# A change to a kernel

A Trainium2 kernel in Tile. Each change is traced through the code before it is run; then its result is given, and at the end why.

## The inputs

From the reference program:

~~~python
kernel_name = 'mk_rec_standalone_d1_rec_5d73a8'
def setup_inputs(seed: int = 0):
    np.random.seed(seed)
    _w = jnp.asarray
    def _rec_inputs():
        import jax
        import jax.numpy as jnp
        _rk = jax.random.key(seed)
        r_feat = -0.000292821 + 1.00034 * jax.random.normal(jax.random.fold_in(_rk, 1), (16384, 256), jnp.float32)
        r_bids = jax.random.randint(jax.random.fold_in(_rk, 2), (16384,), 0, 8, jnp.int32)
        return r_feat, r_bids
    r_feat, r_bids = _rec_inputs()
    def _L0_rec_setup():
        import jax, jax.numpy as jnp
        import numpy as np
        B = 8
        LMAX = 3072
        IN_DIM = 256
        RED = 8
        EPS = 1e-05
        NEG = -1000000000.0
        key = jax.random.key(seed)
        ks = jax.random.split(key, 8)
        N = 16384
        d = IN_DIM
        dqk = d // RED
        feat = jax.random.normal(ks[0], (N, d), jnp.float32)
        bids = jnp.sort(jax.random.randint(ks[1], (N,), 0, B)).astype(jnp.int32)
        s = 1.0 / np.sqrt(d)
        Wq = jax.random.normal(ks[2], (d, dqk), jnp.float32) * s
        Wk = jax.random.normal(ks[3], (d, dqk), jnp.float32) * s
        Wv = jax.random.normal(ks[4], (d, d), jnp.float32) * s
        Wt = jax.random.normal(ks[5], (d, d), jnp.float32) * s
        gamma = jnp.ones((d,), jnp.float32)
        beta = jnp.zeros((d,), jnp.float32)
        return {'feat': feat, 'bids': bids, 'Wq': Wq, 'Wk': Wk, 'Wv': Wv, 'Wt': Wt, 'gamma': gamma, 'beta': beta}
    _L0_rec_all = _L0_rec_setup()
    _L0_rec_in = {k: v for k, v in _L0_rec_all.items() if k in ('Wq', 'Wk', 'Wv', 'Wt', 'gamma', 'beta', )}
    del _L0_rec_all
    return {
        "r_feat": r_feat,
        "r_bids": r_bids,
        "L0_rec_Wq": _L0_rec_in["Wq"],
        "L0_rec_Wk": _L0_rec_in["Wk"],
        "L0_rec_Wv": _L0_rec_in["Wv"],
        "L0_rec_Wt": _L0_rec_in["Wt"],
        "L0_rec_gamma": _L0_rec_in["gamma"],
        "L0_rec_beta": _L0_rec_in["beta"],
    }
~~~

## The kernel

This version passes the check below. Parts that the changes do not touch are left out, as marked.

~~~python
from contextlib import ExitStack
import concourse.bass as bass
import concourse.tile as tile
from concourse import mybir
from concourse.bass import ds, ts
from concourse.masks import make_identity
from concourse._compat import with_exitstack
F32 = mybir.dt.float32
I32 = mybir.dt.int32
BF16 = mybir.dt.bfloat16
F16 = mybir.dt.float16
F8 = mybir.dt.float8e4
# ... lines 13 to 17 left out
P = 128
NB = 8
# ... lines 20 to 23 left out
CT = CH // P
CAP = (LMAX // CH + 1) * CH
FT = 6
FW = FT * P
LT = 3
# ... lines 29 to 43 left out
):
    nc = tc.nc
    N, D = feat.shape
    DQ = wq.shape[1]
    J = N // P
    DH = D // P
    assert J == P and N == P * J and DH == 2 and DQ == 32
    const = ctx.enter_context(tc.tile_pool(name="const", bufs=1))
    dram = ctx.enter_context(tc.tile_pool(name="dram", bufs=1, space=DRAM))
    FB = 19
    TR = -(-(N + NB + CH) // (P * FB)) * P * FB
    t_rows = dram.tile([TR, D], F32, name="t_rows")
    x_rows = dram.tile([TR, D], F32, name="x_rows")
    ident = const.tile([P, P], F32, name="ident")
    make_identity(nc, ident)
    ones = const.tile([P, P], F32, name="ones")
# ... lines 60 to 64 left out
    eps_t = const.tile([P, 1], F32, name="eps_t")
    nc.vector.memset(eps_t, EPS)
    ridx = const.tile([P, J], I32, name="ridx")
    with ExitStack() as att:
        keep = att.enter_context(tc.tile_pool(name="keep", bufs=1))
        n_bc = keep.tile([P, NB], F32, name="n_bc")
# ... lines 71 to 75 left out
        with ExitStack() as prep:
            pp = prep.enter_context(tc.tile_pool(name="prep", bufs=1))
            pps = prep.enter_context(tc.tile_pool(name="prep_ps", bufs=1, space=PSUM))
# ... lines 79 to 104 left out
            irow = pp.tile([P, P], F32, name="irow")
            iota_f(irow, [[1, P]], 0, 0, [P, P], "irow_i")
            pcol = pp.tile([P, 1], F32, name="pcol")
# ... lines 108 to 116 left out
            for m in range(DH):
                ps = pps.tile([P, D], F32, tag="w", name=f"ps_wvT{m}")
# ... lines 119 to 121 left out
            for h in range(DH):
                ps = pps.tile([P, D], F32, tag="w", name=f"ps_wvt{h}")
# ... lines 124 to 156 left out
            sel = pp.tile([NB, P], F32, name="sel")
# ... lines 158 to 190 left out
            def tmp(name):
                return pp.tile([P, J], F32, name=name)
            pos = tmp("pos")
            of_segment(pos, st_bc)
            nc.vector.tensor_sub(pos, tok, pos)
            below, above, neg, same = tmp("below"), tmp("above"), tmp("neg"), tmp("same")
# ... lines 197 to 215 left out
            cbeg = pp.tile([P, NB], F32, name="cbeg")
# ... lines 217 to 227 left out
            gbase = pp.tile([P, NB], F32, name="gbase")
# ... lines 229 to 254 left out
            for side, (a, c) in enumerate(((0, -LMAX), (LMAX - 1, -1))):
                at, at2 = tmp(f"at{side}"), tmp(f"at2{side}")
# ... lines 257 to 268 left out
            zrow = pp.tile([P, NB], F32, name="zrow")
# ... lines 270 to 284 left out
        seg = att.enter_context(tc.tile_pool(name="seg", bufs=1))
# ... lines 286 to 291 left out
        acc = seg.tile([P, CT, D], F32, name="acc")
        den = seg.tile([P, CT], F32, name="den")
        nmax = seg.tile([P, CT], F32, name="nmax")
        for b in range(NB):
# ... lines 296 to 349 left out
            with tc.tile_pool(name=f"psB{b}", bufs=2, space=PSUM) as psB:
                with tc.For_i(0, n_chunks) as qc:
# ... lines 352 to 355 left out
                    with tc.For_i(0, n_chunks) as kc:
                        for t in range(CT):
                            one = slice(t, t + 1)
# ... lines 359 to 379 left out
                            po = psB.tile([P, D], F32, tag="po", name=f"po{b}")
# ... lines 381 to 401 left out
    GT = 8
    fin = ctx.enter_context(tc.tile_pool(name="fin", bufs=1))
    io = ctx.enter_context(tc.tile_pool(name="io", bufs=3))
# ... lines 405 to 434 left out
    for g in range(J // GT):
        nc.vector.tensor_tensor(tt[g], tt[g], over_tokens(stat["mean"]), ALU.subtract)
        sq = io.tile([P, GT, D], F32, tag="y", name=f"sq{g}")
# ... lines 438 to 442 left out
    nc.vector.tensor_mul(stat["scale"], stat["scale"], gamma_bc)
# ... lines 444 to 449 left out
        nc.vector.tensor_tensor(y, tt[g], over_tokens(stat["scale"]), ALU.mult)
# ... lines 451 to 453 left out
ENGINES = ("PE", "ACT", "DVE", "POOL", "SP")
RINGS = {"POOL": 48, "SP": 40, "ACT": 16}
class Op:
    __slots__ = (
        "n", "eng", "emit", "dma", "when", "seq", "waits", "needed", "bit", "val",
        "know", "slot", "loose", "carrier", "quiet",
    )
class Program:
    def __init__(self, nc):
# ... lines 463 to 473 left out
        self.loose, self.done = nc.alloc_semaphore("of_rows"), nc.alloc_semaphore("groups_done")
# ... lines 475 to 477 left out
    def box(self, ap):
        name = ap.tensor.name
        pat = [tuple(x) for x in ap.ap]
        if name not in self.where:
            lo = ap.offset
            hi = lo + sum((n - 1) * s for s, n in pat) + 1
# ... lines 484 to 501 left out
    def op(self, eng, emit, reads=(), writes=(), dma=False, after=(), loose=False, quiet=False):
        o = Op()
        o.n = len(self.ops)
        o.eng, o.emit, o.dma, o.when = eng, emit, dma, self.when
# ... lines 506 to 538 left out
    def settle(self, o, deps):
        eng = o.eng
# ... lines 541 to 569 left out
        clock, mask = base
        clock = dict(clock)
        waits = []
        for d in sorted(dma_want, key=lambda x: -x.n):
            if not mask >> d.bit & 1:
                waits.append(d)
                mask |= 1 << d.bit
                clock, mask = self.merge((clock, mask), d.know)
        for e, (s, d) in sorted(want.items(), key=lambda x: -x[1][1].n):
            if clock.get(e, 0) < s:
                waits.append(d)
                clock[e] = s
                clock, mask = self.merge((clock, mask), d.know)
# ... lines 583 to 597 left out
    def register(self, eng, e, ap, hi, lo=0):
        def emit(x):
            self.regs[(eng, e)] = x.value_load(ap, min_val=lo, max_val=hi)
        self.op(eng, emit, [ap], [], quiet=True)
# ... lines 602 to 604 left out
        self.op(eng, emit, quiet=True)
    def values_of_waits(self):
# ... lines 607 to 627 left out
        done, at = set(), {e: 0 for e in ENGINES}
        moved = True
        while moved:
            moved = False
            for e, ops in order.items():
                while at[e] < len(ops) and all(d.carrier in done for d in ops[at[e]].waits):
# ... lines 634 to 636 left out
        for e, ops in order.items():
            assert at[e] == len(ops), (e, at[e], len(ops), [(d.eng, d.n) for d in ops[at[e]].waits])
        return order
    def run(self):
        nc = self.nc
        order = self.values_of_waits()
        sems = {e: nc.alloc_semaphore(f"at_{e}") for e in ENGINES}
# ... lines 644 to 648 left out
        held = [loose, *sems.values(), *(s for ring in rings.values() for s in ring)]
# ... lines 650 to 662 left out
        def stream(eng):
            ops = order[eng]
            def go(e):
                k = 0
                while k < len(ops):
# ... lines 668 to 672 left out
                    end = k
# ... lines 674 to 684 left out
            block.tensor(stream("PE"))
# ... lines 686 to 689 left out
        self.pg, self.when = pg, when
    def __enter__(self):
        self.old, self.pg.when = self.pg.when, self.when
    def __exit__(self, *_):
        self.pg.when = self.old
class Fast(Program):
    def given(self, e, k):
        return _Given(self, (e, k))
    def mm(self, out, lhsT, rhs, start=True, stop=True):
        return self.op(
            "PE", lambda e: e.matmul(out, lhsT, rhs, start=start, stop=stop, skip_group_check=True),
            [lhsT, rhs], [out],
        )
    def tr(self, out, in_, ident):
        return self.op("PE", lambda e: e.transpose(out, in_, ident), [in_, ident], [out])
    def act(self, out, in_, func, bias=0.0, scale=1.0):
        more = [x for x in (bias, scale) if not isinstance(x, (int, float))]
        return self.op(
            "ACT", lambda e: e.activation(out, in_, func, bias=bias, scale=scale), [in_, *more], [out]
        )
    def copy(self, eng, out, in_):
        if eng == "ACT":
            return self.op("ACT", lambda e: e.copy(out, in_), [in_], [out])
        return self.op(eng, lambda e: e.tensor_copy(out, in_), [in_], [out])
    def tt(self, out, a, b, op, eng="DVE"):
        return self.op(eng, lambda e: e.tensor_tensor(out, a, b, op), [a, b], [out])
    def ts(self, out, a, s1, op0, s2=None, op1=ALU.bypass, accum=None, eng="DVE"):
        more = [x for x in (s1, s2) if x is not None and not isinstance(x, (int, float))]
        outs = [out] if accum is None else [out, accum]
        return self.op(
            eng,
            lambda e: e.tensor_scalar(
                out, a, s1, s2, op0, op1, accum_out=accum, **({"saturate": False} if out.dtype == F8 else {})
            )
            if accum is not None
            else e.tensor_scalar(out, a, s1, s2, op0, op1),
            [a, *more], outs,
        )
# ... lines 728 to 737 left out
    def red(self, out, in_, op=ALU.add):
        return self.op("DVE", lambda e: e.tensor_reduce(out, in_, AX.X, op), [in_], [out])
    def scan(self, out, a, b):
        return self.op(
            "DVE", lambda e: e.tensor_tensor_scan(out, a, b, 0.0, ALU.mult, ALU.add), [a, b], [out]
# ... lines 743 to 747 left out
    def set(self, eng, out, value):
        return self.op(eng, lambda e: e.memset(out, value), [], [out])
# ... lines 750 to 757 left out
    def dma(self, queue, out, in_, after=()):
        return self.op(queue, lambda e: e.dma_start(out, in_), [in_], [out], dma=True, after=after)
    def gather(self, out, table, ind, n, track=True):
        return self.op(
            "POOL",
            lambda e: e.indirect_dma_start(
                out=out, out_offset=None, in_=table,
                in_offset=bass.IndirectOffsetOnAxis(ap=ind, axis=0), bounds_check=n - 1, oob_is_err=False,
            ),
            [ind, table] if track else [ind], [out], dma=True,
        )
    def put(self, table, ind, src, n):
        return self.op(
            "POOL",
            lambda e: e.indirect_dma_start(
                out=table, out_offset=bass.IndirectOffsetOnAxis(ap=ind, axis=0), in_=src,
                in_offset=None, bounds_check=n - 1, oob_is_err=False,
            ),
            [ind, src], [], dma=True, loose=True,
        )
def fast_path(nc, feat, bids, wq, wk, wv, wt, gamma, beta, out, bad):
    N, D = feat.shape
    DQ = wq.shape[1]
    J = N // P
    DH = D // P
    assert J == P and N == P * J and DH == 2 and DQ == 32
    GT = 8
# ... lines 785 to 790 stand in the diff
    room = ExitStack()
    start = nc._sbuf_addr_for_side("left")
    start += -start % 64
    end = start
    plan = []
    def at(name, shape, dtype, off):
        h = nc.alloc_sbuf_tensor_at(name, shape, dtype, offset=off)
        pg.place(h, "SB", off, mybir.dt.size(dtype))
        return h
    def new(name, shape, dtype=F32):
        nonlocal end
        size = mybir.dt.size(dtype)
        for d in shape[1:]:
            size *= d
        plan.append((name, shape, dtype, end))
# ... lines 806 to 820 stand in the diff
    q[1], k[1] = new("q1", [P, FT * P]), new("k1", [P, 2, P])
    pa[1] = new("pa1", [P, FT, QA])
    at_values = end
# ... lines 824 to 827 left out
    at_before = end
    q[0], k[0] = new("q0", [P, FT * P]), new("k0", [P, 2, P])
    pa[0] = new("pa0", [P, FT, QA])
    at_lists = end
# ... lines 832 to 844 stand in the diff
    by_reads = new("by_reads", [P, 3, P])
    ecat = new("ecat", [P, 2, D])
    xl, tl = new("xl", [P, LT, D]), new("tl", [P, LT, D])
    eb = [new("eb0", [P, GT * P], BF16), new("eb1", [P, GT * P], BF16)]
    sel = at("sel", [P, FT, P], F32, addr(eb[0]))
    sel6 = at("sel6", [P, 2, P], F32, addr(eb[0]) + FT * P * 4)
# ... lines 851 to 876 stand in the diff
    lastg, third_l = new("lastg", [1, 1], I32), new("third_l", [1, 1], I32)
# ... lines 878 to 893 stand in the diff
        for d in shape[1:]:
            size *= d
        h = at(name, shape, dtype, tmp_at)
        tmp_at += size + -size % 32
        assert tmp_at <= tmp_end
        return h
    wv_sb, wt_sb, wvT = tmp("wv_sb", [P, DH, D]), tmp("wt_sb", [P, DH, D]), tmp("wvT", [P, DH, D])
    zt = tmp("zt", [P, D])
    b_i, bs_i = (tmp(x, [P, J], I32) for x in ("b_i", "bs_i"))
    tri, onesb, sm, sa, sc_ = (
        tmp("tri", [P, P], BF16), tmp("onesb", [P, P], BF16), tmp("sm", [P, P]), tmp("sa", [P, P]),
# ... lines 905 to 908 left out
    nwi, wfl = tmp("nwi", [P, 2], I32), tmp("wfl", [P, 2])
    less, hit1, hit2, popc, stv, lowp = (
        tmp(x, [P, NB]) for x in ("less", "hit1", "hit2", "popc", "stv", "lowp")
    )
    graw = tmp("graw", [P, 2, 32])
    o3 = tmp("o3", [P, NB, J], BF16)
    m3, w3 = tmp("m3", [P, NB, J], BF16), tmp("w3", [P, NB, J])
    own_b = tmp("own_b", [P, J], BF16)
    b_f, tok, same, own = (tmp(x, [P, J]) for x in ("b_f", "tok", "same", "own"))
    lose, row = (tmp(x, [P, J]) for x in ("lose", "row"))
    pci = tmp("pci", [P, 1], I32)
# ... lines 920 to 929 stand in the diff
        h = room.enter_context(nc.psum_tensor(f"ps{i}", [P, 512], F32))
        pg.place(h, f"PS{i}", 0, 4)
        bank.append(h)
    ps_s, ps_o, ps_m = bank[0:4], bank[4:6], bank[6:8]
# ... lines 934 to 938 left out
    t_rows = nc.dram_tensor("t_rows", [NB * FW, D], F32, kind="Internal").ap()
    row_of = nc.dram_tensor("row_of", [N, 1], I32, kind="Internal").ap()
    edge_of = nc.dram_tensor("edge_of", [N], BF16, kind="Internal").ap()
# ... lines 942 to 973 left out
    pg.copy("DVE", wfl[:, 0:1], nwi[:, 0:1])
    pg.tt(wfl[:, 1:2], pcol[:], wfl[:, 0:1], ALU.subtract)
    pg.tt(wfl[:, 0:1], pcol[:], wfl[:, 0:1], ALU.add)
    for eng in ENGINES:
        pg.leave(eng)
    def blank(h):
        for b in bank[h]:
            pg.copy(
# ... lines 982 to 988 stand in the diff
    pg.set("POOL", reads_r[:], 0.0)
    pg.set("POOL", eps_t[:], EPS)
    pg.set("POOL", ones_n[:], 1.0 / N)
    pg.set("POOL", rdens[:], 1.0)
    pg.set("POOL", graw[:], 0.0)
    pg.set("POOL", acc[:], 0.0)
    for i in range(2):
        pg.set("POOL", vs[i][:, :, D : D + 1], 1.0)
# ... lines 997 to 1002 left out
    def prefix(lo, hi, ps=None):
        n = hi - lo
        ps = ps or nb()
# ... lines 1006 to 1013 left out
        def last_():
            up = min(hi, NB)
            pg.ts(armf[:, lo:up], n_bc[0:1, lo:up], 4.0 * P, ALU.is_ge)
            pg.stt(tiles_i[:, lo:up], n_bc[0:1, lo:up], 5.0 * P, armf[:, lo:up], ALU.is_ge, ALU.add)
        return first, then, last_
    def spread(e, ps=None, eng="ACT"):
# ... lines 1020 to 1022 left out
        pg.copy(eng, dl[:, e % 2, 0:J], b)
    def list_tests(e, T, part=None):
        if part != 1:
            pg.ts(ge[:, e % 2, 0 : T * P], it16[:, 0 : T * P], cbeg[:, e : e + 1], ALU.is_ge)
        if part == 0:
            return
        if e < NB:
            at_ = e * FT
            pg.ts(mask[:, at_ : at_ + T], rcol[:, 0:T], n_1[:, e : e + 1], ALU.is_ge, NEG, ALU.mult)
            pg.ts(reads_r[:, at_ : at_ + T], rcol[:, 0:T], n_bc[:, e : e + 1], ALU.is_lt)
# ... lines 1033 to 1056 stand in the diff
    def into_xT(h, lo, hi, src):
        pg.act(xT[:, h, lo:hi], src, AF.Identity, bias=negx[:, h : h + 1])
# ... lines 1059 to 1065 stand in the diff
        for t in range(4, 6):
# ... lines 1067 to 1073 stand in the diff
    def project(e, c):
        b = nb()
        lo, n = c * QA, (QA if c == 0 else QB)
        for t in (None,) if c == 0 else (4, 5):
            at0, w = (0, QA) if t is None else ((t - 4) * P, P)
            with present(e, t or 0):
                for h in range(DH):
                    pg.mm(
                        b[:, at0 : at0 + w], w4[:, h, :], xT[:, h, lo + at0 : lo + at0 + w],
                        start=(h == 0), stop=(h == DH - 1),
                    )
        qe, ke = q[e % 2], k[e % 2]
        with present(e, 4 * c):
            pg.act(qe[0:96, lo : lo + n], b[0:96, 0:n], AF.Identity, bias=cqk[0:96, :])
            pg.act(qe[96:P, lo : lo + n], b[0:32, 0:n], AF.Identity, bias=cqk[0:32, :])
            for t in range(n // P):
                g = 32 * t
                pg.copy("DVE", ke[g : g + 32, c, :], b[96:P, t * P : (t + 1) * P])
    def values(e, c, only=None):
        b = nb()
        for i in range(2):
            t = 2 * c + i
            with present(e, t):
                for h in range(DH):
                    pg.mm(
                        b[:, i * D : (i + 1) * D], xT[:, h, t * P : (t + 1) * P], wvt[:, h, :],
                        start=(h == 0), stop=(h == DH - 1),
                    )
        with present(e, 2 * c):
            pg.copy("ACT", vs[e % 2][:, 2 * c : 2 * c + 2, 0:D], b[:].rearrange("p (t d) -> p t d", t=2))
    def scores(e, c, tiles):
        qe, ke = q[e % 2], k[e % 2]
        def bank_of(t, lo, w):
            at0 = lo + (QB if t >= 4 and c == 1 else 0)
            return ps_s[t % 4][:, at0 : at0 + w]
        def product(t, lo, w):
            g = slice(32 * (t % 4), 32 * (t % 4) + 32)
            pg.mm(bank_of(t, lo, w), ke[g, t // 4, :], qe[g, c * QA + lo : c * QA + lo + w])
        if c == 0:
            for t in tiles:
                with present(e, t):
                    product(t, 0, QA)
            for t in tiles:
                with present(e, t):
                    m = e * FT + t
                    pg.act(pa[e % 2][:, t, :], bank_of(t, 0, QA), AF.Exp, bias=mask[:, m : m + 1])
            return
        with pg.given(e, 0):
            for t in range(5):
                product(t, 0, P)
        with pg.given(e, 1):
            for t in range(5):
                product(t, P, P)
            product(5, 0, QB)
        for k_, parts in ((0, [(t, 0, P) for t in range(5)]), (1, [(t, P, P) for t in range(5)] + [(5, 0, QB)])):
            with pg.given(e, k_):
                for t, lo, w in parts:
                    m = e * FT + t
                    pg.act(pb[:, t, lo : lo + w], bank_of(t, lo, w), AF.Exp, bias=mask[:, m : m + 1])
# ... lines 1133 to 1139 stand in the diff
                    start=(t == 0), stop=(t == 3),
# ... lines 1141 to 1154 stand in the diff
            pg.copy("ACT", spot[:], ones[:, 0:1])
        if u in (3, 5):
            lo, n = (0, 4) if u == 3 else (4, 2)
# ... lines 1158 to 1178 stand in the diff
    pg.scan(lm[:, 0, 0:J], ones[:], own0[:])
    first, then, last_ = prefix(0, 1)
    spread(0)
    for g in (1, 2):
        pg.copy("ACT", w4[:, :, g * DQ : (g + 1) * DQ], w4[:, :, 0:DQ])
    zero_rows(1)
# ... lines 1185 to 1191 stand in the diff
    h0()
    h1 = list_half(0, 1, ps_s[3])
    pg.tt(sm[:], sm[:], sc_[:], ALU.subtract)
    pg.tt(sm[:], sm[:], sa[:], ALU.add)
    sA, sB = ps_o
    pg.mm(sA[:, 0:NB], sm[:], less[:])
    pg.mm(sB[:, 256:257], sm[:], ones[:, 0:1])
    then()
    pg.ts(ident[:], irow[:], pcol[:], ALU.is_equal)
    pg.ts(popc[:, 0:1], sB[:, 256:257], 7.0, ALU.add, 0.5, ALU.mult)
    pg.ts(hit1[:], sA[:, 0:NB], popc[:, 0:1], ALU.is_equal)
# ... lines 1203 to 1209 stand in the diff
            pg.tr(b[:, h * P : (h + 1) * P], wv_sb[:, h, m * P : (m + 1) * P], ident[:])
        pg.copy("ACT", wvT[:, m, :], b[:, 0:D])
    def wv_wt(h):
        b = bank[2 + h]
        for m in range(DH):
            pg.mm(b[:, 0:D], wvT[:, m, h * P : (h + 1) * P], wt_sb[:, m, :], start=(m == 0), stop=(m == 1))
        pg.copy("ACT", wvt[:, h, :], b[:, 0:D])
    pg.mm(sA[:, 0:NB], sm[:], less[:])
# ... lines 1218 to 1232 left out
    def owners(e):
# ... lines 1234 to 1239 left out
        pg.scan(lm[:, e, 0:J], ones[:], own1[:])
    bx = [bank[0], bank[1]]
    def turned(t):
        for h in range(DH):
            pg.tr(bx[h][:, t * P : (t + 1) * P], xs[:, t, h * P : (h + 1) * P], ident[:])
    turned(0)
    for h in range(DH):
        pg.red(xsum[:, h : h + 1], bx[h][:, 0:P])
    pg.ts(negx[:], xsum[:], rc[:], ALU.mult, -1.0, ALU.mult)
    wv_wt(0)
# ... lines 1250 to 1256 stand in the diff
    first, then, last_ = prefix(1, 2)
    spread(1, ps_s[3])
    pg.ts(cqk[:], sA[:, 0:1], -1.0, ALU.mult)
    first()
    list_tests(1, FT, 0)
    for h in range(DH):
        into_xT(h, 0, QB, bx[h][:, 0:QB])
    h0, h1 = list_half(1, 0, ps_s[2]), list_half(1, 1, ps_s[3])
    turned(3)
    then()
    list_tests(1, FT, 1)
# ... lines 1268 to 1295 stand in the diff
    pg.tr32(gb[:].rearrange("p s i -> p (s i)"), graw[:].rearrange("p s i -> p (s i)"))
    work = []
    def slot(n=1):
        for _ in range(n):
            if work:
                work.pop(0)()
    def everyone():
# ... lines 1303 to 1326 left out
        def g2():
            def by_e(x):
                return x.unsqueeze(2).to_broadcast([1, NB, NG])
            def by_g(x):
                return x.unsqueeze(1).to_broadcast([1, NB, NG])
            pg.ts(g16[:], irow[0:1, 0:NG], float(GT * P), ALU.mult)
            pg.tt(gcmp[:], by_e(st_hi[0:1, :]), by_g(g16[:]), ALU.is_gt)
            pg.ts(g16[:], g16[:], float(GT * P), ALU.add)
            pg.tt(gcmp2[:], by_g(g16[:]), by_e(st_lo[0:1, :]), ALU.is_gt)
            pg.tt(gcmp[:], gcmp[:], gcmp2[:], ALU.mult)
            pg.tt(gcmp[:], gcmp[:], by_g(turn_of[:]), ALU.mult)
            pg.red(grp[:], gcmp[:], ALU.max)
            pg.ts(upto[:], grp[:], 1.0, ALU.max)
# ... lines 1340 to 1350 stand in the diff
        def a():
            pg.ts(frow[:], ecol[:], float(FW), ALU.mult)
            pg.stt(gbase[:], frow[:], 1.0, cbeg[:, 0:NB], ALU.subtract, ALU.add)
            pg.tt(w3[:], lm[:, 0:NB, 0:J], over_j(gbase[:]), ALU.add)
# ... lines 1355 to 1384 left out
        def g():
# ... lines 1386 to 1389 left out
            ps = nb()
# ... lines 1391 to 1403 left out
        def counts():
# ... lines 1405 to 1410 left out
            ps = nb()
            pg.mm(ps[:, 0:4], we[:], s7[:].rearrange("p s i -> p (s i)"))
            pg.ts(cnt7[:].rearrange("p s i -> p (s i)"), ps[:, 0:4], float(N), ALU.mult)
            for i in (1, 0):
                e, lo = NB - 1 - i, 4 * i
# ... lines 1416 to 1463 left out
    def one_hot():
        C = NG // 2
        def part(c):
# ... lines 1467 to 1475 left out
            def end():
# ... lines 1477 to 1482 left out
        ps = [part(c) for c in range(C)]
# ... lines 1484 to 1491 left out
    def group_in(i, after=()):
        pg.dma("SP", fb[i % NF][:], feat3[ORDER[i]], after)
# ... lines 1494 to 1497 left out
    lag, ready = [], []
    steps = {0: (1, 2, 3, 4, 5), 1: (0, 1, 3), 2: (1, 2, 3, 5)}
    def third_list():
        first, then, last_ = prefix(3, 4)
# ... lines 1502 to 1508 left out
    for e in range(NB - 1):
        n = e + 1
        for eng in ("PE", "ACT", "DVE"):
# ... lines 1512 to 1519 left out
        for u in range(FT):
            if 0 < e and ahead < NB and u == 0:
                first = list_half(ahead, 0, ps_s[2])
            if e == 4 and u == 2:
# ... lines 1524 to 1530 stand in the diff
                xt_main(n, 0)
                xt_main(n, 1)
                first()
                list_tests(2, FT, 0)
                then()
                list_tests(2, FT, 1)
                last_()
# ... lines 1538 to 1549 left out
            if e == 5 and 1 <= u < 1 + LT:
# ... lines 1551 to 1554 left out
            if u == 4 and e + 3 < NB and e:
                list_tests(e + 3, FT)
            if u == 4:
# ... lines 1558 to 1578 stand in the diff
            if u == 4:
                scores(n, 0, range(4, 6))
            if u == 5:
                values(n, 2)
# ... lines 1583 to 1609 stand in the diff
    for x in lag:
        square(*x)
# ... lines 1612 to 1621 stand in the diff
            scores(e, 1, None)
        attended(e, u)
        for x in ready:
            moments(*x)
        ready = [(e, u)]
        if u == 1:
            for t in range(3, FT):
# ... lines 1629 to 1638 stand in the diff
        attended(e, u)
    pg.act(ecat[:, 1, :], ecat[:, 0, :], AF.Square)
    for u in (0, 1, 2):
        choose_rows(u)
    pg.mm(sums[:], ones_n[:], acc[:].rearrange("p s d -> p (s d)"), start=True, stop=False)
    for u in (4, 5):
        choose_rows(u)
        choose_ahead(u)
# ... lines 1647 to 1653 stand in the diff
    pg.mm(b_e[:, 0:D], ident[:], ecat[:, 0, :], start=False, stop=True)
    def unit(i, x):
        return fb[i % NF][:, x : x + 2, :].rearrange("p t d -> p (t d)")
# ... lines 1657 to 1663 stand in the diff
    pg.tr32(st_t[:], sums[:])
    mq = st_t[:].rearrange("p (s c i) -> p s c i", s=2, i=32)[:, :, :, 0:1].rearrange("p s c i -> p s (c i)")
    pg.tt(v8[:], mq[:, 0, :], mq[:, 0, :], ALU.mult)
    pg.tt(v8[:], mq[:, 1, :], v8[:], ALU.subtract)
    pg.ts(v8[:], v8[:], 0.0, ALU.max)
    pg.act(s8[:], v8[:], AF.Sqrt, bias=eps_t[:])
    pg.recip(s8[:], s8[:])
    pg.tt(ss8[:, 0, :], s8[:], gt_, ALU.mult)
    pg.tt(v8[:], mq[:, 0, :], ss8[:, 0, :], ALU.mult)
    pg.tt(ss8[:, 1, :], bt_, v8[:], ALU.subtract)
# ... lines 1674 to 1677 left out
    scale, shift = ss[:, 0:D], ss[:, D : 2 * D]
# ... lines 1679 to 1683 left out
    for r in range(2):
        h = slice(64 * r, 64 * r + 64)
        pg.tt(y3[h, r, :], ye[h, :], yh[h, :], ALU.subtract)
    def normal(parts):
        def over_t(a, T):
            return a.unsqueeze(1).to_broadcast([P, T, D])
        for step in range(3):
            for when, y, x, T in parts:
                with when():
                    if step < 2:
                        pg.tt(y, y, over_t((scale, shift)[step], T), (ALU.mult, ALU.add)[step])
# ... lines 1695 to 1704 stand in the diff
    def finish(w):
        pg.op("SP", lambda e: e.sem_inc(done, 1), [], [], after=[w])
    stores, counted = [], 0
    for c in range(NG // 2):
        pair = (2 * c, 2 * c + 1)
        for x in range(0, GT, 2):
# ... lines 1711 to 1722 left out
            for r, i in enumerate(pair):
                if by_act:
                    pg.copy("ACT", unit(i, x), pf[r][:])
                elif early:
                    pg.copy("DVE", unit(i, x), pf[r][:])
                else:
                    pg.tt(unit(i, x), unit(i, x), pf[r][:], ALU.add)
        for i in pair:
            f = fb[i % NF]
# ... lines 1732 to 1739 stand in the diff
        for e in {1: (0,), 2: (1,), 3: (2,), 4: (3, 4), 5: (5, 6), 6: (7,)}.get(c, ()):
            rows(e)
        if c == 6:
            normal([(ExitStack, tl[:], xl[:], LT)])
        if c == 2:
            pg.ts(good[:], rdens[:], LIM, ALU.is_lt)
            pg.stt(good[:], rdens[:], 1.0 / LIM, good[:], ALU.is_gt, ALU.mult, accum=odd[:])
            pg.ts(odd[:], odd[:], -1.0, ALU.mult, float(TT), ALU.add)
# ... lines 1748 to 1757 stand in the diff
        pg.register(eng, "bad", bad[0:1, 0:1], P * NB * FT + NB + 1)
    for x in stores[counted:]:
        finish(x)
    pg.op("POOL", lambda x: (x.wait_ge(done, 1), x.wait_ge(done, pg.regs[("POOL", "lastg")])), [], [])
    for t in range(LT):
        with ExitStack() if t < LT - 1 else pg.given("third", 0):
            pg.put(out, idx[:, TT + t : TT + t + 1], tl[:, t, :], N)
    held = pg.run()
    held.append(pg.done)
    room.close()
# ... lines 1768 to 1770 left out
    nc.gpsimd.wait_ge(pg.loose, pg.regs[("POOL", "writes")])
# ... lines 1772 to 1777 left out
def whole(nc, feat, bids, wq, wk, wv, wt, gamma, beta, out):
    with nc.sbuf_tensor("bad", [P, 1], I32) as bad:
        regs, marks = fast_path(nc, feat, bids, wq, wk, wv, wt, gamma, beta, out, bad)
        engines = {"PE": nc.tensor, "ACT": nc.scalar, "DVE": nc.vector, "POOL": nc.gpsimd, "SP": nc.sync}
        for name, eng in engines.items():
# ... lines 1783 to 1800 left out
def kernel(**inputs):
# ... lines 1802 to 1806 left out
    for name in _INS:
        a = np.ascontiguousarray(inputs[name])
        arrays[f"in_{name}"] = a
        args.append(
            nc.dram_tensor(f"in_{name}", a.shape, mybir.dt.from_np(a.dtype), kind="ExternalInput").ap()
        )
    for i, (shape, dtype) in enumerate(_OUTS):
        dt = mybir.dt.from_np(np.dtype(dtype))
        args.append(nc.dram_tensor(f"out_{i}", shape, dt, kind="ExternalOutput").ap())
# ... lines 1816 to 1818 left out
~~~

## The check

Each version is built for the chip and then run in the instruction-level simulator with its race detector on. The run must end, and the outputs must be finite and agree with the reference within bounds. A version can fail by a data race, a semaphore race, a deadlock, NaN or inf, wrong values, a read of memory that it has not written, or a refusal by the build. The simulator fills memory that was never written with NaN and refuses most reads of bytes that still belong to an earlier tile. Tile gives a tile its slot at its first write; tiles of one tag take their slots in the order in which the code first writes them, while other ready work may be reordered; a deadlock over slots is found when the kernel is built.

## Change 1, to the kernel above

~~~diff
--- before.py
+++ after.py
@@ -785,6 +785,7 @@
     NG = J // GT
     NL = NB + 1
     TT = NB * FT
+    TS = TT - 2
     EDGE = (NB - 2) * FW + 4 * P
     QA, QB = 4 * P, 2 * P
     pg = Fast(nc)
@@ -806,15 +807,23 @@
         h = at(name, shape, dtype, end)
         end += size + -size % 32
         return h
+    def many(name, n, w=1):
+        h = new(name, [P, n * w])
+        return [h[:, i * w : (i + 1) * w] for i in range(n)]
     def addr(h):
         return pg.where[h.name][1]
-    xs = new("xs", [P, TT, D])
+    def slot_of(e, u):
+        return e * FT + u - (2 if e else 0)
+    def tiles_of(e):
+        return FT if e else 4
+    rooms = [new(f"room{i}", [P, GT, D]) for i in range(2)]
+    xs = new("xs", [P, TS, D])
     hot = new("hot", [P, NG // 2, GT, P], F8)
     SQ = 4
-    tk = new("tk", [P, TT + SQ, D])
-    sq = [tk[:, TT + i, :] for i in range(SQ)]
+    tk = new("tk", [P, TS + SQ, D])
+    sq = [tk[:, TS + i, :] for i in range(SQ)]
     pa, vs, q, k = [None] * 2, [None] * 2, [None] * 2, [None] * 2
-    at_end = addr(tk) + TT * D * 4
+    at_end = addr(tk) + TS * D * 4
     pb = new("pb", [P, FT, QB])
     vs[1] = new("vs1", [P, FT, D + 1])
     at_scores = end
@@ -832,13 +841,11 @@
     lm, dl = new("lm", [P, NL, J], BF16), new("dl", [P, 2, J + 2], BF16)
     ge = new("ge", [P, 2, FT * P], BF16)
     it16 = new("it16", [P, FT * P], F16)
-    pos, below, above = new("pos", [P, J]), new("below", [P, J]), new("above", [P, J])
-    free_at = [at_lists]
+    free_at = [addr(x) for x in rooms] + [at_lists]
     for x in (at_before, at_values, at_scores, at_end):
         free_at += [x, x + 8192]
     NF = len(free_at)
     fb = [at(f"f{i}", [P, GT, D], F32, x) for i, x in enumerate(free_at)]
-    assert end >= at_lists + 8192
     ident, ones, irow = new("ident", [P, P]), new("ones", [P, P]), new("irow", [P, P])
     ones_n = new("ones_n", [P, P])
     acc = new("acc", [P, 2, D])
@@ -851,26 +858,26 @@
     st_t = at("st_t", [P, 2 * D], F32, addr(eb[0]))
     ss = at("ss", [P, 2 * D], F32, addr(eb[1]))
     ye = at("ye", [P, D], F32, addr(acc) + 1024)
-    yh = at("yh", [P, D], BF16, addr(acc))
-    y3 = new("y3", [P, 2, D], BF16)
-    ehot = new("ehot", [P, 1])
-    pcol, pm, emod = new("pcol", [P, 1]), new("pm", [P, 1]), new("emod", [P, 1])
+    yh = at("yh", [P, D], BF16, addr(by_reads))
+    y3 = at("y3", [P, 2, D], BF16, addr(acc))
+    pcol, pm, emod, ehot, wc, e8, off, first_p = many("cols", 8)
+    cqk, rc, eps_t, spot, spot2, odd, ecf = many("more_cols", 7)
+    cbeg, n_bc, n_1, over, cnt_f = many("by_list", 5, NL)
+    v8, s8, zrow, gbase, frow = many("by_segment", 5, NB)
     ecol, rcol = new("ecol", [P, NB]), new("rcol", [P, FT])
-    cbeg, n_bc = new("cbeg", [P, NL]), new("n_bc", [P, NL])
-    n_1 = new("n_1", [P, NL])
     later = new("later", [P, 2])
-    rsq, cnt7, e7, ew = new("rsq", [P, D]), new("cnt7", [P, 2, 2]), new("e7", [P, 2]), new("ew", [P, 2, FT])
-    hc, wc, s7 = new("hc", [P, NG // 2]), new("wc", [P, 1]), new("s7", [P, 2, 2])
-    e8, eof, off, first_p = new("e8", [P, 1]), new("eof", [P, 2]), new("off", [P, 1]), new("first_p", [P, 1])
+    rsq = at("rsq", [P, D], F32, addr(ecat) + 1024)
+    cnt7, e7, ew = new("cnt7", [P, 2, 2]), new("e7", [P, 2]), new("ew", [P, 2, FT])
+    hc, s7 = new("hc", [P, NG // 2]), new("s7", [P, 2, 2])
+    eof = new("eof", [P, 2])
     crow, cown, cidx = new("crow", [32, 1], I32), new("cown", [32, 1]), new("cidx", [32, 1], I32)
     cdiag = new("cdiag", [32, 2 * NB])
     mask, idx = new("mask", [P, TT]), new("idx", [P, TT + LT], I32)
     reads_r, rdens = new("reads_r", [P, TT]), new("rdens", [P, TT])
     jc = new("jc", [P, FT])
-    xsum, negx, cqk, rc = new("xsum", [P, 2]), new("negx", [P, 2]), new("cqk", [P, 1]), new("rc", [P, 1])
+    xsum, negx = new("xsum", [P, 2]), new("negx", [P, 2])
     rid_f, one_b = new("rid_f", [P, 2, LT]), new("one_b", [P, 1], BF16)
     eidx, ridl, idxo = new("eidx", [P, 1], I32), new("ridl", [P, LT], I32), new("idxo", [P, LT], I32)
-    eps_t, spot, spot2 = new("eps_t", [P, 1]), new("spot", [P, 1]), new("spot2", [P, 1])
     armf, arm = new("armf", [1, NB]), new("arm", [1, 2 * NB], I32)
     upto = new("upto", [1, NB], I32)
     tiles_i, writes = new("tiles_i", [1, NB], I32), new("writes", [1, 1], I32)
@@ -878,16 +885,13 @@
     gb = new("gb", [P, 2, 32])
     gt_, bt_ = gb[:, 0, 0:NB], gb[:, 1, 0:NB]
     ss8 = new("ss8", [P, 2, NB])
-    v8, s8 = new("v8", [P, NB]), new("s8", [P, NB])
-    odd, over = new("odd", [P, 1]), new("over", [P, NL])
     good = new("good", [P, TT])
-    zrow, gbase, frow = new("zrow", [P, NB]), new("gbase", [P, NB]), new("frow", [P, NB])
     edge = new("edge", [P, 2, NB])
-    pick, ecf = new("pick", [P, 2 * NB]), new("ecf", [P, 1])
-    we = new("we", [P, P])
-    cnt_f, turn_of = new("cnt_f", [P, NL]), new("turn_of", [1, NG])
-    tmp_at = addr(tk) + (3 * FT - 2) * D * 4
-    tmp_end = addr(tk) + TT * D * 4
+    pick = new("pick", [P, 2 * NB])
+    we = at("we", [P, P], F32, addr(irow))
+    turn_of = new("turn_of", [1, NG])
+    tmp_at = addr(tk) + (3 * FT - 4) * D * 4
+    tmp_end = addr(tk) + TS * D * 4
     def tmp(name, shape, dtype=F32):
         nonlocal tmp_at
         size = mybir.dt.size(dtype)
@@ -920,10 +924,12 @@
     st_bc, st_lo, st_hi = (tmp(x, [P, NB]) for x in ("st_bc", "st_lo", "st_hi"))
     at1, at2 = tmp("at1", [P, J]), tmp("at2", [P, J])
     at_h = tmp("at_h", [P, J], BF16)
+    pos, below, above = tmp("pos", [P, J]), tmp("below", [P, J]), tmp("above", [P, J])
     row_i = tmp("row_i", [P, J], I32)
     g16, gcmp = tmp("g16", [1, NG]), tmp("gcmp", [1, NB, NG])
     gcmp2 = at("gcmp2", [1, NB, NG], F32, addr(row))
     grp, parts_i = tmp("grp", [1, NB]), tmp("parts_i", [P, 1], I32)
+    assert end >= at_lists + 8192
     room.enter_context(nc.sbuf_tensor("arena", [P, (end - start + 127) // 4], F32))
     bank = []
     for i in range(8):
@@ -982,7 +988,10 @@
                 "ACT", b[:].rearrange("p (n c) -> p n c", n=4), ones[:].unsqueeze(1).to_broadcast([P, 4, P])
             )
     def zero_rows(e):
-        pg.copy("ACT", xs[:, e * FT : (e + 1) * FT, :], zt[:].unsqueeze(1).to_broadcast([P, FT, D]))
+        n = tiles_of(e)
+        pg.copy(
+            "ACT", xs[:, slot_of(e, 0) : slot_of(e, 0) + n, :], zt[:].unsqueeze(1).to_broadcast([P, n, D])
+        )
     zero_rows(0)
     blank(slice(4, 6))
     pg.dma("SP", bs_i[0 : P - PS, :], bids2[PS:P, :])
@@ -1033,24 +1042,27 @@
     came = {}
     def list_half(e, h, ps):
         at_ = e * FT
-        pc = ps[:, 0 : 3 * (J + 1)].rearrange("p (t x) -> p t x", t=3)
-        for t in range(3):
+        n = 1 if e == 0 and h else 3
+        pc = ps[:, 0 : n * (J + 1)].rearrange("p (t x) -> p t x", t=n)
+        for t in range(n):
             c = 3 * h + t
             pg.mm(pc[:, t, :], ge[:, e % 2, c * P : (c + 1) * P], dl[:, e % 2, 0 : J + 1])
         def finish():
-            for t in range(3):
+            for t in range(n):
                 c = 3 * h + t
                 pg.ts(
                     junk[t % 2][:], pc[:, t, 0:J], rcol[:, c : c + 1], ALU.is_le, None, ALU.add,
                     accum=jc[:, c : c + 1],
                 )
             pg.tt(
-                idx[:, at_ + 3 * h : at_ + 3 * h + 3], pc[:, :, J : J + 1].rearrange("p t x -> p (t x)"),
-                jc[:, 3 * h : 3 * h + 3], ALU.add,
+                idx[:, at_ + 3 * h : at_ + 3 * h + n], pc[:, :, J : J + 1].rearrange("p t x -> p (t x)"),
+                jc[:, 3 * h : 3 * h + n], ALU.add,
             )
-            for t in range(3 * h, 3 * h + 3):
+            for t in range(3 * h, 3 * h + n):
                 if e < NB:
-                    came[e] = pg.gather(xs[:, at_ + t, :], feat, idx[:, at_ + t : at_ + t + 1], N, track=False)
+                    came[e] = pg.gather(
+                        xs[:, slot_of(e, t), :], feat, idx[:, at_ + t : at_ + t + 1], N, track=False
+                    )
         return finish
     def present(e, t):
         return ExitStack() if t < 4 else pg.given(e, t - 4)
@@ -1059,7 +1071,7 @@
     def xt_main(e, h):
         b = nb()
         for t in range(4):
-            pg.tr(b[:, t * P : (t + 1) * P], xs[:, e * FT + t, h * P : (h + 1) * P], ident[:])
+            pg.tr(b[:, t * P : (t + 1) * P], xs[:, slot_of(e, t), h * P : (h + 1) * P], ident[:])
         into_xT(h, 0, QA, b[:])
     def xt_rest(e):
         b = nb()
@@ -1067,7 +1079,7 @@
             with present(e, t):
                 for h in range(DH):
                     lo = h * QB + (t - 4) * P
-                    pg.tr(b[:, lo : lo + P], xs[:, e * FT + t, h * P : (h + 1) * P], ident[:])
+                    pg.tr(b[:, lo : lo + P], xs[:, slot_of(e, t), h * P : (h + 1) * P], ident[:])
         with present(e, 4):
             for h in range(DH):
                 into_xT(h, QA, QA + QB, b[:, h * QB : (h + 1) * QB])
@@ -1133,7 +1145,7 @@
     def attend(e, u):
         po = ps_o[u % 2]
         src, w = (pa[e % 2], u) if u < 4 else (pb, u - 4)
-        for t in (0, 1, 2, 4, 5, 3):
+        for t in (0, 1, 2, 4, 5, 3) if e else range(4):
             with present(e, max(t, u)):
                 pg.mm(
                     po[:, 0 : D + 1], src[:, t, w * P : (w + 1) * P], vs[e % 2][:, t, :],
@@ -1141,14 +1153,14 @@
                 )
     def attended(e, u):
         po = ps_o[u % 2]
-        m = e * FT + u
+        m, at_ = e * FT + u, slot_of(e, u)
         last = e == NB - 1
         with present(e, u if last else 0):
             pg.recip(rdens[:, m : m + 1], po[:, D : D + 1])
         if last and u >= 4:
             pg.set("DVE", spot2[:], 0.0)
         with present(e, u if last else 0):
-            pg.act(tk[:, m, :], po[:, 0:D], AF.Identity, scale=rdens[:, m : m + 1])
+            pg.act(tk[:, at_, :], po[:, 0:D], AF.Identity, scale=rdens[:, m : m + 1])
             if last:
                 pg.act(sq[m % SQ], po[:, 0:D], AF.Square, scale=rdens[:, m : m + 1])
         if last and u >= 4:
@@ -1158,21 +1170,21 @@
             r = e * FW + lo * P
             pg.dma(
                 "ACT" if (e, u) == (NB - 2, 5) else "SP", t_rows[r : r + n * P, :].rearrange("(t p) d -> p t d", p=P),
-                tk[:, e * FT + lo : e * FT + lo + n, :],
+                tk[:, slot_of(e, lo) : slot_of(e, lo) + n, :],
             )
     def mark(po):
         pg.mm(po[:, 510:511], ident[:], ones[:, 0:1])
     def square(e, u):
         m = e * FT + u
-        pg.act(sq[m % SQ], tk[:, m, :], AF.Square)
+        pg.act(sq[m % SQ], tk[:, slot_of(e, u), :], AF.Square)
     def moments(e, u):
-        m = e * FT + u
+        m, at_ = e * FT + u, slot_of(e, u)
         one = reads_r[:, m : m + 1]
-        two = bass.AP(tk, m * D, [[(TT + SQ) * D, P], [(TT + m % SQ - m) * D, 2], [1, D]])
+        two = bass.AP(tk, at_ * D, [[(TS + SQ) * D, P], [(TS + m % SQ - at_) * D, 2], [1, D]])
         pg.op(
             "DVE",
             lambda e: e.scalar_tensor_tensor(acc[:], two, one, acc[:], ALU.mult, ALU.add),
-            [tk[:, m, :], sq[m % SQ], one, acc[:]], [acc[:]],
+            [tk[:, at_, :], sq[m % SQ], one, acc[:]], [acc[:]],
         )
     cast_bids()
     pg.ts(own0[:], b_f[:], 0.0, ALU.is_equal, pm[:], ALU.mult)
@@ -1185,7 +1197,7 @@
     pg.ts(less[:], ecol[:], b_f[:, 0:1], ALU.is_gt)
     pg.ts(sa[:], irow[:], pcol[:], ALU.is_ge)
     first()
-    list_tests(0, FT, 0)
+    list_tests(0, 4, 0)
     h0 = list_half(0, 0, ps_s[2])
     pg.stt(sm[:], irow[:], wfl[:, 0:1], sa[:], ALU.is_lt, ALU.mult)
     pg.ts(sc_[:], irow[:], wfl[:, 1:2], ALU.is_ge)
@@ -1203,7 +1215,7 @@
     pg.mm(sB[:, 0:NB], b_f[:], hit1[:])
     h1()
     pg.tt(less[:], sB[:, 0:NB], ecol[:], ALU.is_lt)
-    list_tests(0, FT, 1)
+    list_tests(0, 4, 1)
     def wv_turned(m):
         b = bank[m]
         for h in range(DH):
@@ -1250,7 +1262,6 @@
     turned(1)
     for h in range(DH):
         pg.mm(sA[:, 0:1], w4[:, h, :], negx[:, h : h + 1], start=(h == 0), stop=(h == 1))
-    last_()
     owners(1)
     turned(2)
     wv_wt(1)
@@ -1268,28 +1279,24 @@
     for h in range(DH):
         into_xT(h, QB, QA, bx[h][:, QB:QA])
     h0()
-    for eng in ("PE", "ACT", "DVE"):
-        pg.register(eng, 0, tiles_i[0:1, 0:1], 2)
     project(0, 0)
-    xt_rest(0)
     h1()
     last_()
     for e in range(2, NB):
-        pg.dma("SP", xs[:, e * FT : (e + 1) * FT, :], zt[:].unsqueeze(1).to_broadcast([P, FT, D]), [came[1]])
+        pg.dma(
+            "SP", xs[:, slot_of(e, 0) : slot_of(e, 0) + FT, :], zt[:].unsqueeze(1).to_broadcast([P, FT, D]),
+            [came[1]],
+        )
     for x in (xl, tl, ecat):
         n = x.shape[1]
         pg.dma("SP", x[:], zt[:].unsqueeze(1).to_broadcast([P, n, D]))
     pg.set("POOL", ridl[:], NB * FW)
-    pg.set("POOL", y3[:], 0.0)
     pg.set("POOL", crow[:], 30000)
     for i, g in enumerate(ORDER):
         pg.set("POOL", turn_of[:, g : g + 1], float(i + 1))
     values(0, 0)
     scores(0, 0, range(4))
-    project(0, 1)
     values(0, 1)
-    scores(0, 0, range(4, 6))
-    values(0, 2)
     mark(ps_o[0])
     pg.copy("ACT", spot[:], ones[:, 0:1])
     owners(2)
@@ -1340,11 +1347,12 @@
             pg.red(lastg[:], grp[:], ALU.max)
             pg.ts(lastg[:], lastg[:], 1, ALU.max)
             pg.ts(third_l[:], n_bc[0:1, NB:NL], float((LT - 1) * P), ALU.is_gt)
-            pg.copy("DVE", armf[:], tiles_i[:])
-            pg.red(grp[:, 0:1], armf[:])
+            pg.copy("DVE", armf[:, 1:NB], tiles_i[:, 1:NB])
+            pg.red(grp[:, 0:1], armf[:, 1:NB])
             pg.tt(grp[:, 0:1], grp[:, 0:1], third_l[:], ALU.add)
             pg.ts(writes[:], grp[:, 0:1], float(4 * NB + LT - 1), ALU.add, 16.0, ALU.mult)
-            pg.ts(over[:, 0:NB], n_bc[:, 0:NB], float(FW), ALU.is_ge)
+            pg.ts(over[:, 0:1], n_bc[:, 0:1], 4.0 * P, ALU.is_ge)
+            pg.ts(over[:, 1:NB], n_bc[:, 1:NB], float(FW), ALU.is_ge)
             pg.ts(over[:, NB:NL], n_bc[:, NB:NL], float(LW), ALU.is_ge)
         return [a, b, c, d, f, g, g2]
     def tables():
@@ -1524,7 +1532,8 @@
                 lost = list_half(NB, 0, nb())
             if e == 5 and 2 <= u < 2 + LT:
                 doubled(u - 2)
-            attend(e, u)
+            if u < tiles_of(e):
+                attend(e, u)
             if e == 0 and u == 0:
                 first, then, last_ = prefix(2, 3, ps_s[2])
                 spread(2, ps_s[3])
@@ -1558,21 +1567,23 @@
                 values(n, 0)
             if u == 5:
                 values(n, 1)
-            attended(e, u)
+            if u < tiles_of(e):
+                attended(e, u)
             if u == 0:
                 if ahead < NB:
                     second()
                 if e == NB - 2:
                     for t in range(LT):
                         pg.gather(tl[:, t, :], t_rows[0 : (NB - 2) * FW, :], ridl[:, t : t + 1], (NB - 2) * FW)
-                    group_in(0)
+                    group_in(2)
                 if e:
                     xt_main(n, 0)
                     xt_main(n, 1)
             if u == 1:
                 xt_rest(n)
                 project(n, 0)
-                scores(e, 1, None)
+                if e:
+                    scores(e, 1, None)
             if u == 3:
                 project(n, 1)
                 scores(n, 0, range(4))
@@ -1583,27 +1594,31 @@
             for x in ready:
                 moments(*x)
             ready = []
-            lag.append((e, u))
+            if u < tiles_of(e):
+                lag.append((e, u))
             for _ in range(0 if e == 0 else 2 if u % 2 else 1):
                 if lag:
                     square(*lag[0])
                     ready.append(lag.pop(0))
             if e == 0 and u in (1, 5):
                 pg.copy("ACT", spot[:], ones[:, 0:1])
+            if e == NB - 3 and u in (1, 2):
+                group_in(u - 1)
             if e == NB - 2 and u == 4:
                 pg.gather(ecat[:, 0, :], t_rows[0:EDGE, :], eidx[:], EDGE)
-                group_in(1)
-                group_in(2)
+                group_in(3)
+                group_in(4)
             if e == NB - 2 and u >= 3:
                 repeated(u - 3)
             if e == 4 and u == 3:
-                pg.set("POOL", tk[:, TT - 2 : TT, :], 0.0)
+                pg.set("POOL", tk[:, TS - 2 : TS, :], 0.0)
                 pg.register("POOL", "writes", writes[:], 16 * (6 * NB + LT), 16 * (4 * NB + LT - 1))
                 pg.register("POOL", "lastg", lastg[:], NG, 1)
                 pg.register("POOL", "third", third_l[:], 1)
                 for e_ in range(NB):
                     pg.register("POOL", ("g", e_), upto[0:1, e_ : e_ + 1], NG, 1)
-                    pg.register("POOL", e_, tiles_i[0:1, e_ : e_ + 1], 2)
+                    if e_:
+                        pg.register("POOL", e_, tiles_i[0:1, e_ : e_ + 1], 2)
     slot(99)
     e = NB - 1
     b_e, sums = ps_m
@@ -1612,10 +1627,10 @@
         ready.append(x)
     def choose_rows(u):
         with present(e, u):
-            pg.mm(b_e[:, 0:D], sel[:, u, :], tk[:, e * FT + u, :], start=(u == 0), stop=False)
+            pg.mm(b_e[:, 0:D], sel[:, u, :], tk[:, slot_of(e, u), :], start=(u == 0), stop=False)
     def choose_ahead(u):
         with present(e - 1, u):
-            pg.mm(b_e[:, 0:D], sel6[:, u - 4, :], tk[:, (e - 1) * FT + u, :], start=False, stop=False)
+            pg.mm(b_e[:, 0:D], sel6[:, u - 4, :], tk[:, slot_of(e - 1, u), :], start=False, stop=False)
     for u in range(4):
         attend(e, u)
         if u == 2:
@@ -1629,10 +1644,10 @@
                 m = e * FT + t
                 pg.ts(by_reads[:, t - 3, :], ones_n[:], reads_r[:, m : m + 1], ALU.mult)
         if u == 0:
-            group_in(3)
-            group_in(4)
-    group_in(5)
-    group_in(6)
+            group_in(5)
+            group_in(6)
+    group_in(7)
+    group_in(8)
     for u in (4, 5):
         attend(e, u)
         mark(ps_s[3])
@@ -1647,7 +1662,7 @@
     for u in (4, 5, 3):
         m = e * FT + u
         with present(e, u):
-            pg.mm(sums[:, 0:D], by_reads[:, u - 3, :], tk[:, m, :], start=False, stop=False)
+            pg.mm(sums[:, 0:D], by_reads[:, u - 3, :], tk[:, slot_of(e, u), :], start=False, stop=False)
             pg.mm(sums[:, D : 2 * D], by_reads[:, u - 3, :], sq[m % SQ], start=False, stop=False)
     choose_rows(3)
     pg.mm(sums[:], we[:], ecat[:].rearrange("p s d -> p (s d)"), start=False, stop=True)
@@ -1657,7 +1672,8 @@
     for x in (0, 2, 4):
         for r in range(2):
             pg.mm(bank[x + r][:], ident[:], unit(r, x), start=True, stop=False)
-    for i in range(7, NF):
+    pg.set("POOL", y3[:], 0.0)
+    for i in range(9, NF):
         group_in(i)
     for t in range(LT):
         pg.gather(tl[:, t, :], t_rows, ridl[:, t : t + 1], NB * FW)
@@ -1695,10 +1711,10 @@
                     else:
                         pg.stt(y, y, 0.0, x, ALU.max, ALU.add)
     def rows(e):
-        m = e * FT
+        m = slot_of(e, 0)
         parts = [
             ((lambda lo=lo: present(e, lo)), tk[:, m + lo : m + hi, :], xs[:, m + lo : m + hi, :], hi - lo)
-            for lo, hi in ((4, 5), (5, 6), (0, 4))
+            for lo, hi in (((4, 5), (5, 6), (0, 4)) if e else ((0, 4),))
         ]
         normal(parts)
     done = pg.done
@@ -1732,8 +1748,8 @@
             stores.append(
                 pg.op("SP", lambda e, i=i, f=f: e.dma_start(out3[ORDER[i]], f[:]), [f[:]], [], dma=True)
             )
-            if i >= 3 and i - 3 + NF < NG:
-                group_in(i - 3 + NF)
+            if i >= 4 and i - 4 + NF < NG:
+                group_in(i - 4 + NF)
             while counted < i - 1 or counted < min(i, 3):
                 finish(stores[counted])
                 counted += 1
@@ -1748,10 +1764,10 @@
             pg.red(cnt_f[:, 0:1], over[:])
     for e in range(NB):
         pg.op("POOL", lambda x, e=e: (x.wait_ge(done, 1), x.wait_ge(done, pg.regs[("POOL", ("g", e))])), [], [])
-        for t in range(FT):
+        for t in range(tiles_of(e)):
             m = e * FT + t
             with present(e, t):
-                pg.put(out, idx[:, m : m + 1], tk[:, m, :], N)
+                pg.put(out, idx[:, m : m + 1], tk[:, slot_of(e, t), :], N)
     pg.mm(bank[0][:, 0:1], ones[:], odd[:])
     pg.tt(bad[:], bank[0][:, 0:1], cnt_f[:, 0:1], ALU.add)
     for eng in ENGINES:
~~~

### Trace

1. Hunks in order.
- `TS = TT - 2` is 46. Helpers `many`, `slot_of` and `tiles_of` are added, along with two 8192-byte `rooms`. `xs` and `tk` shrink to 46 slots.
- `pos`, `below` and `above` leave the list region. `free_at` gains two entries. The assert on `at_lists + 8192` moves down.
- Small tensors are packed. `yh` moves to `by_reads`, `y3` to `acc`, `rsq` to `ecat`+1024 and `we` to `irow`.
- `tmp_at` and `tmp_end` shift. `pos`, `below` and `above` become temporaries.
- `zero_rows`, `list_half`, `xt_*`, `attended`, `square`, `moments`, `choose_*`, `rows` and the final puts use `slot_of`. Segment 0 has four tiles.
- Segment 0 loses its register, `xt_rest`, `project(0, 1)`, `values(0, 2)` and second scores. The `writes` and `over` formulas follow.
- `group_in` numbers shift by two, with new loads at e=5. The refill becomes `i - 4 + NF`.

2. Slots. `slot_of(0, 3)` = 3, `slot_of(1, 0)` = 4, `slot_of(2, 4)` = 14 and `slot_of(7, 5)` = 45. The last fits in TS = 46 and no two collide. In `moments` the partition pitch is (46+4)·D and the second element starts at (46 + m%4)·D, which is `sq[m % SQ]`. This closes.

3. Segment 0 with four tiles. `attend` runs `range(4)` with start at t=0 and stop at t=3. `list_half(0, 1)` has n=1, so its product, test, idx write and gather all concern tile 3. `lag` skips u=4 and u=5. The puts stop at `tiles_of(0)`. `rdens` for m=4 and m=5 keeps the 1.0 set by POOL, so the `good` count against TT still holds. More than 512 rows raises `over[:, 0:1]`.

4. Write count. Segment 0 gives 4 puts. Segments 1 to 7 give 28 plus their `tiles_i` sum, which now starts at column 1. The lists give LT-1 plus `third_l`. The formula `4*NB + LT-1` plus that sum matches. No reader of POOL register 0 remains in the printed lines, because `present(0, t)` is only called with t<4 and `attended` for e=0 uses `present(e, 0)`.

5. Group buffers. `free_at` has 2+1+8 = 11 entries. Index 0 and 1 are the rooms, 2 is `at_lists`, 3/4 `at_before`, 5/6 `at_values`, 7/8 `at_scores` and 9/10 `at_end`. The loads shift to match: old 0 becomes 2, 1/2 become 3/4, 3/4 become 5/6, 5/6 become 7/8, and 7.. becomes 9... At i=4 the refill loads group 11 into `fb[0]` after store 0. At i=8 it loads group 15 into `fb[4]` after store 4. Groups 10 and 11 are consumed at c=5, after i=4. The store lists `[f[:]]` as a read and the load writes it, so an edge exists. This closes.

6. Temporaries. The region is 32 slots both before and after (48-16 and 46-14), or 32768 bytes. The printed names, with the three new ones, come to about 26.4 KB. Lines 905 to 908 are left out, so the total cannot be formed and no failure is claimed. `pos` and its companions lie at byte 23680 or later, in slots 37 and up, which `attended` first writes around e=6, u=3. Their late readers are partly left out.

7. Does each free region still contain the buffer placed on it? The buffer is `fb[i] = at(f"f{i}", [P, GT, D], F32, x)`, 8·256·4 = 8192 bytes per partition. For `at_end`: `sq` 4096 + `pb` 6144 + `vs1` 6168 padded to 6176 = 16416, against 16384 needed. That closes.

8. For `at_lists`, line 832 onwards gives `lm` 9·128·2 = 2304, `dl` 2·130·2 = 520 padded to 544, `ge` 2·768·2 = 3072 and `it16` 768·2 = 1536. The sum is 7456. Before the change three [P, J] float tensors of 512 bytes followed, giving 8992, and the old assert held at that spot. Now the next `new` is `ident, ones, irow = new(...)`. `at` does not advance `end`, so `ident` occupies bytes 7456 to 7968 after `at_lists` and `ones` occupies 7968 to 8480. `f2` covers bytes 0 to 8192. It overlaps all of `ident` and the first 224 bytes (56 columns) of `ones`.

9. Does the assert stop this? `assert end >= at_lists + 8192` now stands after every persistent allocation. By then `end` includes `ident`, `ones`, `acc`, `by_reads` and the rest, so it holds trivially. The build does not object here.

10. Is `ident` needed after `f2` is loaded? At e = NB-2 = 6, u = 0, `group_in(2)` issues `pg.dma("SP", fb[2 % 11][:], feat3[ORDER[2]])`. That puts feature values over `ident`. Emitted later are `xt_main(7, h)` with `pg.tr(..., ident[:])`, `mark`, `pg.mm(b_e[:, 0:D], ident[:], ecat[:, 0, :])`, and `pg.mm(bank[x + r][:], ident[:], unit(r, x))`. The only printed write that builds it is `pg.ts(ident[:], irow[:], pcol[:], ALU.is_equal)`, far earlier. The last of these needs an identity to add feature rows into the group result, and gets a 128×128 block of normal feature values instead.

11. Is this a race? `pg.place` records the physical offset of each tensor, so `box` gives `f2` and `ident` overlapping ranges. The load then waits on earlier readers and later readers wait on the load. The accesses are ordered and the bytes are written, so what remains is a wrong value.

12. Could the guard send this to the slow path? `bad` comes from `ones` times `odd`, plus `cnt_f`. If every `odd` is 0, corrupted `ones` still gives 0, so nothing detects the wrong output products. The Trainium skill's TensorE page describes a PE transpose as a matmul with identity in transpose mode. Whether the simulator multiplies by the overwritten values there is not shown. If it does, segment 7's scores grow by roughly a hundredfold and `Exp` may overflow. If it only moves data, segment 7 survives and the later ordinary `ident` matmuls still go wrong with finite numbers.

13. Other aliases. `y3` on `acc` is cleared after the `sums` products emitted from `acc`. `yh` on `by_reads` is written after the `by_reads` products. `we` on `irow` and `rsq` on `ecat` have writers in lines left out, so nothing is concluded.

14. Weighing. The overlap of `f2` with `ident` is certain on every schedule, since program order puts the load before the last identity products. Overflow in segment 7 is only possible. The forecast is finite wrong outputs in the groups summed through `ident`, with inf as the lesser alternative.

Verdict before the run: it gives wrong values (chance of passing: 4 in 100).

### Result

The version read memory that it had not written, or went out of bounds.

~~~text
RuntimeError: Attempt to read data for sbuf tensor ident_83 (id: 41) accessed memory that's potentially conflicting with
  - f2_74 (line 798, 
~~~

## Trying a fix

Steps 8 to 10 found this fault: the message, cut off after `line 798,`, names `ident_83` as read and `f2_74` as its conflict, the pair derived there. The repair must reserve 8192 bytes at `at_lists`. The arena looks nearly full, so `by_reads` moves into that room, and `group_in(2)` waits until its products are emitted.

~~~diff
--- before.py
+++ after.py
@@ -847,8 +847,9 @@
     NF = len(free_at)
     fb = [at(f"f{i}", [P, GT, D], F32, x) for i, x in enumerate(free_at)]
+    end = max(end, at_lists + 8192)
     ident, ones, irow = new("ident", [P, P]), new("ones", [P, P]), new("irow", [P, P])
     ones_n = new("ones_n", [P, P])
     acc = new("acc", [P, 2, D])
-    by_reads = new("by_reads", [P, 3, P])
+    by_reads = at("by_reads", [P, 3, P], F32, at_lists)
     ecat = new("ecat", [P, 2, D])
     xl, tl = new("xl", [P, LT, D]), new("tl", [P, LT, D])
@@ -859,5 +860,5 @@
     ss = at("ss", [P, 2 * D], F32, addr(eb[1]))
     ye = at("ye", [P, D], F32, addr(acc) + 1024)
-    yh = at("yh", [P, D], BF16, addr(by_reads))
+    yh = new("yh", [P, D], BF16)
     y3 = at("y3", [P, 2, D], BF16, addr(acc))
     pcol, pm, emod, ehot, wc, e8, off, first_p = many("cols", 8)
@@ -1576,5 +1577,4 @@
                     for t in range(LT):
                         pg.gather(tl[:, t, :], t_rows[0 : (NB - 2) * FW, :], ridl[:, t : t + 1], (NB - 2) * FW)
-                    group_in(2)
                 if e:
                     xt_main(n, 0)
@@ -1674,5 +1674,5 @@
             pg.mm(bank[x + r][:], ident[:], unit(r, x), start=True, stop=False)
     pg.set("POOL", y3[:], 0.0)
-    for i in range(9, NF):
+    for i in (2, *range(9, NF)):
         group_in(i)
     for t in range(LT):
~~~

The gap of 736 bytes keeps `ident` and `ones` outside `f2`. Moving `by_reads` frees 1536 bytes and a separate `yh` takes 512, so the arena ends 288 bytes lower. Group 2 is loaded before its first printed use at c=1. The remaining risks are an early write of `by_reads` in a left-out line, and late reads of `irow` under `we` or of `ecat` under `rsq`, which the first stop could have hidden. A pass is more likely than not. Chance of passing: 66 in 100.

The patched version passed the check.

The run confirms that the reserved room cures the overlap; the patched version was not run on a chip. No run tested the `by_reads`, `yh` and `group_in(2)` hunks alone, and "The arena looks nearly full" partly guesses at left-out lines 824 to 827. The patch gives up the early load of group 2, and with it its overlap with segment 6. The moved assert still checks nothing about `f2` and should stand before `ident`.

## Why change 1 failed

The deciding rule is the check's: it refuses most reads of bytes that were last written as another tensor, here a read under `ident` after `group_in(2)` has loaded the buffer.

Before the change, `pos`, `below` and `above` kept `ident` clear of the buffer: they brought the region to 8992 bytes, and the assert tested that before `ident` was allocated.

A chip would be harmed too: by the code, `pg.mm(bank[x + r][:], ident[:], unit(r, x), ...)` would multiply by feature values (not run).

The trace in hindsight. Steps 8 to 10 found the cause, and their sums hold. Step 11 went wrong with "The accesses are ordered and the bytes are written, so what remains is a wrong value". It assumed without checking that the simulator would let such a read through. `at` makes each name its own tensor through `alloc_sbuf_tensor_at`, so this read under the old name is refused. The stop comes before any output is compared.

Step 12's hundredfold growth is sound as a conditional: with unit-normal features in place of the identity, sums of 128 products scale `q` and `k` by about 11 each. Neither it nor the possible overflow was reached, and step 14 ranked outcomes that the run never reaches.

Step 13 left the aliases of `we` and `rsq` open. The patched version passes with `we` still on `irow` and `rsq` still in `ecat`, so the check found no fault in them.

No step visited one more place. For e = 0, `attended` now stops at u = 3, so its `u in (3, 5)` store never writes `t_rows` rows 512 to 767, although gathers name that range within their table. The patched version leaves this as it is and passes; whether other inputs could lead an index to those rows is not run.

To carry over. When a change moves tensors out of a region that a hand-placed buffer later covers, add up what remains against the buffer's size. If it falls short, see whether the next tensor is read after the buffer is loaded with no new write between, or is written while the buffer's data are still needed. With this checker, most ordered reads under the old name of bytes last written under another are refused before any value is compared.
